# A change to a kernel

A Trainium2 kernel in raw Bass. Each change is traced through the code before it is run; then its result is given, and at the end why.

## The inputs

From the reference program:

~~~python
kernel_name = 'mk_gps_d1_gnn_r8_e74e28'
~~~

The reference program's inputs, by name, type and shape:

~~~text
x: float32 [6250, 256]
src: int32 [106250]
dst: int32 [106250]
edge_attr_16: float32 [106250, 16]
L0_gnn_W1: float32 [256, 256]
L0_gnn_b1: float32 [256]
L0_gnn_W2: float32 [256, 256]
L0_gnn_b2: float32 [256]
L0_gnn_eps: float32 [1]
L0_mix_wq: float32 [256, 256]
L0_mix_bq: float32 [256]
L0_mix_wk: float32 [256, 256]
L0_mix_bk: float32 [256]
L0_mix_wv: float32 [256, 256]
L0_mix_bv: float32 [256]
L0_mix_wo: float32 [256, 256]
L0_mix_bo: float32 [256]
L0_ffn_router_w: float32 [8, 256]
L0_ffn_w1: float32 [8, 256, 256]
L0_ffn_b1: float32 [8, 256]
L0_ffn_w2: float32 [8, 256, 256]
L0_ffn_b2: float32 [8, 256]
~~~

## The kernel

This version passes the check below. Parts that the changes do not touch are left out, as marked.

~~~python
from contextlib import ExitStack
import concourse.bass as bass
from concourse import mybir
F32 = mybir.dt.float32
F32R = mybir.dt.float32r
F16 = mybir.dt.float16
I32 = mybir.dt.int32
U32 = mybir.dt.uint32
ALU = mybir.AluOpType
ACT = mybir.ActivationFunctionType
AX_X = mybir.AxisListType.X
P = 128
D = 256
KH = D // P
N = 6250
NE = 8
HD = 32
TILES = -(-N // P)
LAST_ROWS = N - (TILES - 1) * P
SUPER = 2
STEPS = -(-TILES // SUPER)
E = 106250
J = 18
CUTS = 3
JC = J // CUTS
SEG = J * P
MAX_EXTRA = -(-E // SEG) - 1
CHUNKS = -(-E // (P * 32)) * 32
EDGES = CHUNKS * P + (MAX_EXTRA + 1) * SEG
NO_NODE = TILES * P
TABLE_SCALE = 2048.0
LN_EPS = 1e-5
NORM_EPS = 1e-6
LB = 8
LBATCHES = (TILES - 1) // LB
LN_GROUPS = [(0, 8), (8, 16), (16, 32), (32, TILES)]
LN_MOST = max(b - a for a, b in LN_GROUPS)
MAGIC = 0x5F3759DF
G_CHAIN = 32
CTL_CHUNKS = 7
CTL_CHAIN = CTL_CHUNKS + 12
PASSES = ((0, 0), (0, 1), (1, 0))
class Count:
    def __init__(self, sem, per):
        self.sem, self.per = sem, per
    def wait(self, eng, step, k):
        value = step * self.per + k
        if isinstance(value, int) and value <= 0:
            return
        eng.wait_ge(self.sem, value)
class Chain:
    def __init__(self, sem, per):
        self.sem, self.per, self.step, self.k = sem, per, 0, 0
    def begin(self, step):
        self.step, self.k = step, 0
    def inc(self, ins):
        ins.then_inc(self.sem, 1)
        self.k += 1
    def wait(self, eng):
        eng.wait_ge(self.sem, self.step * self.per + self.k)
def rows_of(tile):
    return LAST_ROWS if isinstance(tile, int) and tile == TILES - 1 else P
def tiles_of(step):
    return TILES - SUPER * step if isinstance(step, int) and step == STEPS - 1 else SUPER
def gps_layer(nc, x_d, src_d, dst_d, w, out_d):
    with ExitStack() as ctx:
        def sb(name, shape, dt=F32):
            return ctx.enter_context(nc.sbuf_tensor(name, shape, dt))
        def sem(name):
            return ctx.enter_context(nc.semaphore(name))
        xn_d = nc.dram_tensor("xn_scratch", [N, D], F32).ap()
        table_d = nc.dram_tensor("table_scratch", [N, 2 * D], F16).ap()
        ctl_d = nc.dram_tensor("control_scratch", [TILES, 2], I32).ap()
        rest_d = nc.dram_tensor("rest_scratch", [TILES * P, D], F32).ap()
        with nc.sbuf_tensor("lx", [P, TILES, D], F32) as lx:
# ... lines 76 to 109 left out
        most = sb("most", [1, 1], I32)
        area = sb("area", [P, 5120])
        tokT = sb("tokT", [P, 2, 2, KH, 2 * P], F32R)
        def two(n, k=512):
            return area[:, n:n + k]
        def view(n):
            return two(n).rearrange("p (t c) -> p t c", t=2)
# ... lines 117 to 127 left out
        d_cur = ring32[:, 0:CHUNKS].bitcast(I32)
        d_next = ring32[:, CHUNKS:2 * CHUNKS].bitcast(I32)
        d_bad = ring32[:, 2 * CHUNKS:3 * CHUNKS]
        d_last = ring32[0:TILES, 3 * CHUNKS:4 * CHUNKS].bitcast(I32)
        d_row = ring32[0:TILES, 4 * CHUNKS:4 * CHUNKS + 2 * P].bitcast(I32).rearrange("p (n c) -> p n c", n=2)
        seg_ends = ring32[0:TILES, 4 * CHUNKS + 2 * P:4 * CHUNKS + 2 * P + MAX_EXTRA]
        ltab0 = 4 * CHUNKS + 2 * P + 64
        ltab = ring32[:, ltab0:ltab0 + 2 * LB * D].bitcast(F16).rearrange("p (b t h c) -> p b t h c", b=2, t=LB, h=2)
        lstat = sb("lstat", [P, TILES, 6])
        lmv = sb("lmv", [P, LN_MOST, 2])
        lv = sb("lv", [P, LN_MOST])
        lt = sb("lt", [P, LN_MOST])
        lrs = sb("lrs", [P, TILES])
        lnm = sb("lnm", [P, TILES])
        cs = sb("cs", [P, 16])
        ctl_i = sb("ctl_i", [P, 2], I32)
        row_i = sb("row_i", [P, 2], I32)
        ksm = sb("ksm", [P, KH, P // HD])
        ksum = sb("ksum", [P, KH])
# ... lines 147 to 177 left out
        bank = [ctx.enter_context(nc.psum_tensor(f"bank{i}", [P, 512], F32)) for i in range(8)]
# ... lines 179 to 181 left out
        s_bias, s_wload, s_wo = sem("bias_loaded"), [sem("weights_loaded0"), sem("weights_loaded1")], sem("wo_loaded")
        s_whi, s_wlo, s_wlo2 = sem("weight_hi"), sem("weight_lo"), sem("weight_lo_late")
        s_const, s_bprep = sem("constants"), sem("biases_prepared")
        s_dst, s_ctlchain, s_viol = sem("dst_loaded"), sem("control_chain"), sem("violations_summed")
        s_ctlo, s_ctl, s_most = sem("control_stored"), sem("control_loaded"), sem("control_complete")
# ... lines 187 to 189 left out
        s_xst = [sem(f"xn_stored{b}") for b in range(LBATCHES + 1)]
# ... lines 191 to 193 left out
        s_mt, s_mhi, s_mlo = sem("mix_transposed"), sem("mix_hi"), sem("mix_lo")
# ... lines 195 to 209 left out
        def count(name, per):
            return Count(sem(name), per)
# ... lines 212 to 233 left out
        def rows(s):
            return P if tiles_of(s) == SUPER else LAST_ROWS
        def super_rows(dram, s):
            if tiles_of(s) == 1:
                return dram[s * SUPER * P:N, :]
            return dram[bass.ds(s * (SUPER * P), SUPER * P), :].rearrange("(t p) c -> p t c", p=P)
        def super_buf(buf, s):
            return buf[0:LAST_ROWS, 0, :] if tiles_of(s) == 1 else buf
        def cut(buf, s):
            return buf[0:rows(s), 0:tiles_of(s)]
        def tokens(buf, s):
            return buf[:, :, 0:(SUPER * P if tiles_of(s) == SUPER else LAST_ROWS)]
        def halves(b):
            return b[:, :].rearrange("p (t c) -> p t c", t=2)
        ORDER = ["trans", "split", "l1 0", "gelu 0", "hot 0 0", "combT", "combcopy", "q", "loadxn", "qexp", "l1 1",
# ... lines 249 to 254 left out
        STAGE = {"a": ("loadxa", "hot", "agg", "h"), "p": ("loadxn",),
# ... lines 256 to 258 left out
        STAGE = {key: stage for stage, keys in STAGE.items() for key in keys}
        AHEAD = {"a": 1, "p": 1, "g": 0, "m": -1}
        LOOP_FROM = 2
        BESIDE_STEPS = 2
        TURNS = (STEPS - 1 - AHEAD["a"] - LOOP_FROM) // 2
        def main_program(eng, stage_fn):
            def step(n, u):
                for name in ORDER:
                    key, *arg = name.split()
                    ahead = AHEAD[STAGE[key]]
                    s = n + ahead
                    if isinstance(n, int) and not (BESIDE_STEPS if STAGE[key] == "a" else 0) <= s < STEPS:
                        continue
                    stage_fn(key, s, [int(n) for n in arg], (u + ahead) % 2)
# ... lines 273 to 276 left out
                    step(turn * 2 + (LOOP_FROM + b), b)
            for n in range(LOOP_FROM + 2 * TURNS, STEPS + 1):
                step(n, n % 2)
        weights = [([w["wk"], w["wv"]], "kv"), ([w["wq"], w["wg1"]], "q1"), ([w["wg2"]], "g2")]
        weights += [([w["we1"][e], w["we2"][e]], e) for e in (NE - 1, *range(NE - 1))]
        PIECES = [0]
        for sources, _ in weights:
            PIECES.append(PIECES[-1] + len(sources))
        EARLY_W = 3
        BESIDE = {1: ["w 3 0"], 3: ["w 3 1"]}
        for n in range(EARLY_W + 1, len(weights)):
            freed = LB * (n - EARLY_W)
            for i in range(2):
                BESIDE.setdefault(min(freed + 2 * i, TILES - 1), []).append(f"w {n} {i}")
        for j, names in {6: ["loadxa 0", "hot 0 0"], 13: ["agg 0 0"], 14: ["hot 0 1"], 23: ["agg 0 1", "loadxa 1"],
                         24: ["hot 1 0"], 33: ["agg 1 0"], 34: ["hot 1 1"], 43: ["agg 1 1"]}.items():
            BESIDE[j] = BESIDE.get(j, []) + names
        def mix_program(eng, tile_fn, weight_fn, stage_fn):
            def hook(j):
                for name in BESIDE.get(j, []):
                    key, *arg = name.split()
                    n = int(arg[0])
                    if key == "w":
                        weight_fn(n, int(arg[1]))
                    elif key == "loadxa":
                        stage_fn(key, n, [], n % 2)
                    else:
                        for part in range(CUTS):
                            stage_fn(key, n, [int(arg[1]), part], n % 2)
                        if key == "agg":
                            stage_fn("h", n, [int(arg[1])], n % 2)
            for j in range(TILES):
                tile_fn(j, j % 2)
                hook(j)
        def pair_program(eng, tile_fn, start=0):
            for u in range(start, 2):
                tile_fn(u, 0, u)
            with eng.Fori(1, TILES // 2) as r:
                for u in range(2):
                    tile_fn(r * 2 + u, r, u)
            for tile in range(TILES // 2 * 2, TILES):
                tile_fn(tile, tile // 2, tile % 2)
        def ln_tiles(b):
            return min(LB * (b + 1), TILES)
        def ln_batch(dram, b):
            if b == LBATCHES:
                return dram[b * LB * P:N, :]
            return dram[b * LB * P:(b + 1) * LB * P, :].rearrange("(t p) c -> p t c", p=P)
        def ln_x(b):
            return lx[0:LAST_ROWS, LB * b, :] if b == LBATCHES else lx[:, LB * b:LB * (b + 1), :]
        def beyond(j, k=TILES):
            return isinstance(j, int) and j >= k
        def wait_tile(eng, s, value):
            if not (isinstance(value, int) and value <= 0):
                eng.wait_ge(s, value)
        def parts(n, part):
            key = weights[n][1]
            if key == "kv":
                dst = [wkv[:, part, :, 0:D], wkv[:, part, :, D:2 * D]]
            elif key == "q1":
                dst = [wq[:, part], wg1[:, part]]
            elif key == "g2":
                dst = [wg2[:, part]]
            else:
                dst = [we1[:, part, key], we2[:, part, key]]
            return [(d, stage_w[:, n % 2, i * KH:(i + 1) * KH, :]) for i, d in enumerate(dst)]
        def staged(n):
            return [(source.rearrange("(k p) n -> p k n", p=P), stage_w[:, n % 2, i * KH:(i + 1) * KH, :])
                    for i, source in enumerate(weights[n][0])]
        def loaded_pieces(n):
            return sum(PIECES[i + 1] - PIECES[i] for i in range(n % 2, n + 1, 2))
        block = ctx.enter_context(nc.Block())
        @block.sync
        def _(sp):
            def load_w(n):
                if n >= 2:
                    sp.wait_ge(s_wlo, PIECES[n - 1])
                for source, to in staged(n):
                    sp.dma_start(to, source).then_inc(s_wload[n % 2], 16)
            for half in range(2):
                cut_ = slice(half * LB // 2, (half + 1) * LB // 2)
                sp.dma_start(lx[:, cut_, :], ln_batch(x_d, 0)[:, cut_]).then_inc(s_lx[half], 16)
            sp.dma_start(ln_x(1), ln_batch(x_d, 1)).then_inc(s_lx[2], 16)
            sp.dma_start(d_cur, dst_d[0:P * CHUNKS].rearrange("(p c) -> p c", p=P)).then_inc(s_dst, 16)
            sp.dma_start(d_next, dst_d[1:P * CHUNKS + 1].rearrange("(p c) -> p c", p=P)).then_inc(s_dst, 16)
            sp.dma_start(d_last, w["last_dst"].broadcast_to([TILES, CHUNKS])).then_inc(s_dst, 16)
            for b in range(2, LBATCHES):
                sp.dma_start(ln_x(b), ln_batch(x_d, b)).then_inc(s_lx[b + 1], 16)
            sp.wait_ge(s_lzero, 1)
            sp.dma_start(ln_x(LBATCHES), ln_batch(x_d, LBATCHES)).then_inc(s_lx[LBATCHES + 1], 16)
            load_w(0)
            for b in range(LBATCHES + 1):
                last = b == LBATCHES
                sp.wait_ge(s_llo, ln_tiles(b))
                rows16 = ltab[0:LAST_ROWS, b % 2, 0].rearrange("p h c -> p (h c)") if last else \
                    ltab[:, b % 2].rearrange("p t h c -> p t (h c)")
                sp.dma_start(ln_batch(table_d, b), rows16).then_inc(s_lout[b % 2], 16)
                if b == 1:
                    load_w(1)
                elif b == 2:
                    load_w(2)
                elif b == 3:
                    sp.wait_ge(s_ctlchain, CTL_CHAIN)
                    sp.dma_start(ctl_d, ctl_i[0:TILES, :]).then_inc(s_ctlo, 16)
                    sp.wait_ge(s_ctlo, 16)
                    sp.dma_start(control[:, :, :], ctl_d.rearrange("(o t) c -> o t c", o=1)).then_inc(s_ctl, 16)
            sp.wait_ge(s_most, 1)
            def start_of(tile):
                return sp.value_load(control[0:1, tile, 0:1] if isinstance(tile, int) else control[0:1, bass.ds(tile, 1), 0],
                                     min_val=0, max_val=E)
            def segment(dram, start):
                return dram[bass.ds(start, SEG)].rearrange("(p j) -> p j", p=P)
            extra = sp.value_load(most[0:1, 0:1], min_val=0, max_val=MAX_EXTRA)
            def table_complete():
                for b in range(2):
                    sp.wait_ge(s_lout[b], 16 * len(range(b, LBATCHES + 1, 2)))
                sp.sem_inc(s_table, 1)
            with sp.If(extra > 0):
# ... lines 395 to 399 left out
                with sp.Fori(0, extra) as k:
                    with sp.Fori(0, TILES) as tile:
                        start = start_of(tile)
                        sp.dma_start(idx_stage[:, 0, :], segment(src_d, start + (k * SEG + SEG))).then_inc(s_xidx, 16)
                        sp.dma_start(dst_stage[:, 0, :], segment(dst_d, start + (k * SEG + SEG))).then_inc(s_xdst, 16)
                        sp.dma_start(xa[:, 0, :], rest_d[bass.ds(tile * P, P), :]).then_inc(s_xbase, 16)
                        sp.wait_ge(s_xadd, 1)
# ... lines 407 to 409 left out
                        sp.sem_clear(s_xout)
            def indices(tile, r, u):
                start = start_of(tile)
                if not (isinstance(r, int) and r == 0):
                    sp.wait_ge(s_gath[u], r * (16 * J))
                    sp.sem_inc(s_gate, 1)
                    sp.wait_ge(c_rel.sem, tile - 1)
                    sp.sem_inc(s_gate, 1)
                sp.dma_start(idx_stage[:, u, :], segment(src_d, start)).then_inc(s_idx[u], 16)
                sp.dma_start(dst_stage[:, u, :], segment(dst_d, start)).then_inc(s_dstl[u], 16)
            sp.sem_inc(s_rest, 1)
            for tile in range(2):
                indices(tile, 0, tile)
            with sp.If(extra < 1):
                table_complete()
            sp.wait_ge(s_lxn, TILES)
            for b in range(LBATCHES + 1):
                sp.dma_start(ln_batch(xn_d, b), ln_x(b)).then_inc(s_xst[b], 16)
                if b == 1:
                    load_w(EARLY_W)
            load_w(EARLY_W + 1)
            sp.dma_start(wo[:, :, :], w["wo"].rearrange("(k p) n -> p k n", p=P)).then_inc(s_wo, 16)
            pair_program(sp, indices, 2)
        @block.gpsimd
        def _(pool):
            pool.memset(lx[:, TILES - 1, :], 0.0).then_inc(s_lzero, 1)
            for u in range(2):
                pool.memset(vf[:, u, :, P:P + 2], 1.0).then_inc(s_kv1, 1)
            pool.memset(ident[:, :], 0.0).then_inc(s_const, 1)
            pool.memset(headmask[:, :], 0.0).then_inc(s_const, 1)
            pool.memset(ones[:, :], 1.0).then_inc(s_const, 1)
            pool.iota(tile_base[:, :], [[P, TILES]], base=0, channel_multiplier=0,
# ... lines 442 to 457 left out
            def weight_lo(n):
                pool.wait_ge(s_whi, PIECES[n + 1])
                for (lo, whole), (hi, _) in zip(parts(n, 1), parts(n, 0)):
                    pool.tensor_tensor(out=lo, in0=whole, in1=hi.bitcast(F32), op=ALU.subtract).then_inc(s_wlo, 1)
            def table_lo(tile):
                t, b = tile % LB, tile // LB
                pool.wait_ge(s_lhi, tile + 1)
                pool.tensor_tensor(out=ltab[:, b % 2, t, 1, :], in0=lx[:, tile, :], in1=ltab[:, b % 2, t, 0, :],
                                   op=ALU.subtract).then_inc(s_llo, 1)
            for tile in range(TILES):
                table_lo(tile)
                if tile == 2 * LB - 1:
                    pool.wait_ge(s_ctlchain, CTL_CHUNKS)
                    for n in range(2):
                        pool.indirect_dma_start(
                            out=d_row[:, n, :], out_offset=None, in_=dst_d[0:(CHUNKS + 1) * P].rearrange("(c p) -> c p", p=P),
                            in_offset=bass.IndirectOffsetOnAxis(ap=row_i[0:TILES, n:n + 1].bitcast(U32), axis=0),
                            bounds_check=CHUNKS, oob_is_err=False).then_inc(s_row[n], 16)
                elif tile == 3 * LB - 1:
                    weight_lo(0)
                elif tile == 5 * LB - 1:
                    weight_lo(1)
            weight_lo(2)
            def gather(u, j, landed):
                pool.indirect_dma_start(
                    out=ring[:, u, j, :].bitcast(F32), out_offset=None, in_=table_d.bitcast(F32),
                    in_offset=bass.IndirectOffsetOnAxis(ap=idx_stage[:, u, j:j + 1].bitcast(U32), axis=0)).then_inc(landed, 16)
            pool.wait_ge(s_table, 1)
            pool.wait_ge(s_most, 1)
            extra = pool.value_load(most[0:1, 0:1], min_val=0, max_val=MAX_EXTRA)
            with pool.If(extra > 0):
# ... lines 489 to 494 left out
            def gathers(tile, r, u):
                pool.wait_ge(s_idx[u], r * 16 + 16)
                if not isinstance(r, int):
                    pool.sem_inc(s_grant, 1)
                if not (isinstance(r, int) and r == 0):
                    pool.wait_ge(c_agg.sem, tile - 1)
                    if not isinstance(r, int):
                        pool.sem_inc(s_grant, 1)
                for j in range(J):
                    gather(u, j, s_gath[u])
            pair_program(pool, gathers)
        @block.scalar
        def _(act):
            act.dma_start(bkv[:, 0, :], w["bk"].broadcast_to([P, D])).then_inc(s_bias, 16)
            act.dma_start(bkv[:, 1, :], w["bv"].broadcast_to([P, D])).then_inc(s_bias, 16)
            act.dma_start(bout[:, :], w["bg2"].broadcast_to([P, D])).then_inc(s_bias, 16)
            act.dma_start(bout2[:, :], w["bo"].broadcast_to([P, D])).then_inc(s_bias, 16)
            act.dma_start(bq[:, :], w["bq"]).then_inc(s_bias, 16)
            act.dma_start(bg1[:, :], w["bg1"]).then_inc(s_bias, 16)
            act.dma_start(be1[:, :, :], w["be1"]).then_inc(s_bias, 16)
            act.dma_start(be2[:, :], w["be2"]).then_inc(s_bias, 16)
            act.dma_start(eps1[:, :], w["eps"].broadcast_to([P, 1])).then_inc(s_bias, 16)
            act.dma_start(wr_f[:, :, :], w["wr"]).then_inc(s_bias, 16)
            def weight_hi(n):
                act.wait_ge(s_wload[n % 2], 16 * loaded_pieces(n))
                for hi, whole in parts(n, 0):
                    act.activation(hi, whole, ACT.Copy).then_inc(s_whi, 1)
            def weight_beside(n, i):
                act.wait_ge(s_wload[n % 2], 16 * loaded_pieces(n))
                if n > EARLY_W and i == 0:
                    b = n - EARLY_W - 1
                    act.wait_ge(s_mt, ln_tiles(b))
                    act.wait_ge(s_xst[b], 16)
                hi, whole = parts(n, 0)[i]
                act.activation(hi, whole, ACT.Copy).then_inc(s_whi, 1)
                if EARLY_W < n < len(weights) - 1 and i == 0:
                    act.wait_ge(s_wlo2, PIECES[n] - PIECES[EARLY_W])
                    for source, to in staged(n + 1):
                        act.dma_start(to, source).then_inc(s_wload[(n + 1) % 2], 16)
            def table_hi(tile):
                t, b = tile % LB, tile // LB
                if t == 0 and b >= 2:
                    act.wait_ge(s_lout[b % 2], 16 * (b // 2))
                act.wait_ge(s_lxn, tile + 1)
                act.activation(ltab[:, b % 2, t, 0, :], lx[:, tile, :], ACT.Copy).then_inc(s_lhi, 1)
            for n, (first, stop) in enumerate(LN_GROUPS):
                act.wait_ge(s_lrs, n + 1)
                for tile in range(first, stop):
                    act.activation(lx[:, tile, :], lx[:, tile, :], ACT.Identity,
                                   bias=lnm[:, tile:tile + 1], scale=lrs[:, tile:tile + 1]).then_inc(s_lxn, 1)
                    if tile > first:
                        table_hi(tile - 1)
                    if tile == 3 * LB - 2:
                        weight_hi(0)
                    elif tile == 5 * LB - 2:
                        weight_hi(1)
                table_hi(stop - 1)
            weight_hi(2)
            act.wait_ge(s_bias, 160)
            act.activation(wr[:, 0], wr_f[:, :, :], ACT.Copy).then_inc(s_wrs, 1)
            def split_mix(j, u):
                r = rows_of(j)
                act.wait_ge(s_mt, j + 1)
                wait_tile(act, s_kvp, j - 1)
                act.activation(mxT[:, u, 0, :, 0:r], halves(ps_mt[u])[:, :, 0:r], ACT.Copy,
                               scale=1.0 / TABLE_SCALE).then_inc(s_mhi, 1)
            def mix_tile(j, u):
                if not beyond(j + 2):
                    split_mix(j + 2, u)
                r = rows_of(j)
                act.wait_ge(s_kb, j + 1)
                wait_tile(act, s_kf, j - 1)
                act.activation(kr[0:r, u, :], kb[0:r, u, :], ACT.Relu, scale=-1.0).then_inc(s_kr, 1)
                act.wait_ge(s_kr, j + 1)
                act.activation(kr[0:r, u, :], kr[0:r, u, :], ACT.Exp, scale=-1.0).then_inc(s_ke, 1)
                wait_tile(act, s_kva, j - 1)
                act.activation(vf[0:r, u, :, 0:P], halves(ps_kvp[u])[0:r, 1, :].rearrange("p (k c) -> p k c", k=KH),
                               ACT.Copy).then_inc(s_vf, 1)
            def stage(key, s, arg, v):
                i = arg[0] if arg else None
                if key == "loadxn":
                    c_tx.wait(act, s, 0)
                    act.dma_start(super_buf(xn2, s), super_rows(xn_d, s)).then_inc(c_xn2.sem, 16)
                elif key == "loadxa":
                    if isinstance(s, int) and s == 0:
                        act.wait_ge(s_table, 1)
                        act.wait_ge(s_rest, 1)
                        act.wait_ge(s_xst[0], 16)
                        stage("loadxn", 0, [], 0)
                    c_h.wait(act, s, 0)
# ... lines 585 to 588 left out
                elif key == "gelu":
# ... lines 590 to 595 left out
                    c_l2.wait(act, s, i - 1)
                    act.activation(tokens(gT[:, i % 2, 0], s), tokens(halves(ps_l1[i % 2]), s), ACT.Copy).then_inc(c_ghi.sem, 1)
                elif key == "store" and not (isinstance(s, int) and s == 0):
                    c_add.wait(act, s, 0)
                    act.dma_start(super_rows(out_d, s - 1), super_buf(acc[:, 1 - v], s - 1)).then_inc(c_out.sem, 16)
                elif key == "combcopy":
                    c_ct.wait(act, s, 1)
                    n = SUPER * P if tiles_of(s) == SUPER else LAST_ROWS
                    act.activation(combT[:, 0:n], ps_l2[1][0:NE, 0:n], ACT.Copy).then_inc(c_ctc.sem, 1)
                elif key == "split":
                    c_x1.wait(act, s, 0)
# ... lines 607 to 609 left out
                    act.activation(tokens(xT[:, 0], s), tokens(halves(ps_g[0]), s), ACT.Copy,
                                   scale=1.0 / TABLE_SCALE).then_inc(c_xhi.sem, 1)
                    c_th.wait(act, s, 1)
                    c_w1.wait(act, s, 0)
                    act.activation(tokens(hT[:, 0], s), tokens(halves(ps_g[1]), s), ACT.Copy,
                                   scale=1.0 / TABLE_SCALE).then_inc(c_hhi.sem, 1)
                elif key == "qexp":
                    c_q.wait(act, s, 1)
# ... lines 618 to 624 left out
                elif key == "relu":
# ... lines 626 to 631 left out
                    c_o.wait(act, s, 0)
                    act.activation(tokens(rTs[:, 0], s), tokens(halves(ps_g[0]), s), ACT.Copy).then_inc(c_rhi.sem, 1)
                elif key == "spread":
                    c_nr.wait(act, s, 1)
                    r, nt = rows(s), tiles_of(s)
                    act.activation(ex[0:r, 0:nt].rearrange("p t (h c) -> p (t h) c", c=HD),
                                   rn8[0:r, 0:nt].rearrange("p t k h -> p (t k h)").rearrange("p (h o) -> p h o", o=1).broadcast_to(
                                       [r, nt * D // HD, HD]), ACT.Copy).then_inc(c_nx.sem, 1)
                elif key == "qsplit":
                    c_qs.wait(act, s, 1)
# ... lines 642 to 674 left out
        def _(pe):
# ... lines 676 to 678 left out
            def chunk_sum(u, j):
                return pe.matmul(ps_agg[:, :], onehot[:, u, j, :], ring[:, u, j, :], start=j == 0, stop=j == J - 1)
# ... lines 681 to 691 left out
            def transposes_mix(j, u):
                r = rows_of(j)
                wait_tile(pe, s_mlo, j - 1)
                for k in range(KH):
                    last = pe.transpose(halves(ps_mt[u])[:, k, 0:r], lx[0:r, j, k * P:(k + 1) * P], ident[0:r, 0:r])
                last.then_inc(s_mt, 1)
# ... lines 698 to 710 left out
            def accumulate_mix(j, u):
                r = rows_of(j)
                pe.wait_ge(s_kf, j + 1)
                pe.wait_ge(s_vf, j + 1)
                for k in range(KH):
                    last = pe.matmul(ps_kva[k][:, 0:P + 1], kf[0:r, u, k * P:(k + 1) * P], vf[0:r, u, k, 0:P + 1],
                                     start=isinstance(j, int) and j == 0, stop=isinstance(j, int) and j == TILES - 1,
                                     skip_group_check=True)
                last.then_inc(s_kva, 1)
            def mix_tile(j, u):
                late = isinstance(j, int) and j < 2
                if not beyond(j + 2) and not late:
                    transposes_mix(j + 2, u)
                project_mix(j, u)
                if late:
                    transposes_mix(j + 2, u)
                if not (isinstance(j, int) and j < 2):
                    accumulate_mix(j - 2, u)
            def product_T(bank_, weight, act_parts, s):
                for half in range(KH):
                    n = 0
                    for wp, ap in PASSES:
                        for k in range(KH):
                            last = pe.matmul(tokens(halves(bank_), s)[:, half], weight[:, wp, k, half * P:(half + 1) * P],
                                             tokens(act_parts[:, ap], s)[:, k], start=n == 0,
                                             stop=n == len(PASSES) * KH - 1, skip_group_check=True)
                            n += 1
                return last
            def product(bank_, pairs, s, t):
                r = rows(s)
                n = 0
                for act_parts, weight in pairs:
                    for wp, ap in PASSES:
                        for k in range(KH):
                            last = pe.matmul(halves(bank_)[0:r, t, :], act_parts[:, ap, k, t * P:t * P + r],
                                             weight[:, wp, k, :], start=n == 0,
                                             stop=n == len(pairs) * len(PASSES) * KH - 1, skip_group_check=True)
                            n += 1
                return last
            def transposes(bank_, src, s, ready=None):
                r = rows(s)
                for t in range(tiles_of(s)):
                    if ready:
                        ready.wait(pe, s, t + 1)
                    for k in range(KH):
                        last = pe.transpose(halves(bank_)[:, k, t * P:t * P + r], src[0:r, t, k * P:(k + 1) * P],
                                            ident[0:r, 0:r])
                return last
            def stage(key, s, arg, v):
# ... lines 760 to 847 left out
                elif key == "agg" and i < tiles_of(s):
# ... lines 849 to 853 left out
                    for j in range(part * JC, (part + 1) * JC):
                        last = chunk_sum(i, j)
                    if part == CUTS - 1:
                        last.then_inc(c_agg.sem, 1)
            pe.wait_ge(s_wlo, PIECES[1])
            pe.wait_ge(s_kv1, 2)
            pe.wait_ge(s_lxn, TILES)
            transposes_mix(0, 0)
            transposes_mix(1, 1)
            mix_program(pe, mix_tile, lambda n, i: None, stage)
            for j in range(TILES - 2, TILES):
                accumulate_mix(j, j % 2)
            pe.wait_ge(s_kvx, 3)
            for k in range(KH):
                last = pe.transpose(ps_g[0][:, k * P:(k + 1) * P], kvm[:, k, :], ident[:, :])
            last.then_inc(s_kvy, 1)
            pe.wait_ge(s_kvx, 6)
            pe.wait_ge(s_wo, 16)
            for k in range(KH):
                last = pe.matmul(halves(ps_g[1])[:, k, :], kvmT[:, k, :], wo[:, k, :], start=True, stop=True)
            last.then_inc(s_kvy, 1)
            pe.wait_ge(s_wlo, PIECES[EARLY_W])
            pe.wait_ge(s_wlo2, PIECES[-1] - PIECES[EARLY_W])
            pe.wait_ge(s_wrs, 2)
            pe.wait_ge(s_kvx, 7)
            main_program(pe, stage)
        @block.vector
        def _(dve):
            def rsqrt(v, y, t, inc, wait):
                inc(dve.tensor_scalar(y.bitcast(I32), v.bitcast(I32), 1, None, ALU.logical_shift_right))
                wait()
                inc(dve.tensor_scalar(y.bitcast(I32), y.bitcast(I32), -1.0, float(MAGIC), ALU.mult, ALU.add))
                for _ in range(3):
                    wait()
                    inc(dve.tensor_tensor(t, y, y, ALU.mult))
                    wait()
                    inc(dve.scalar_tensor_tensor(out=t, in0=t, scalar=-0.5, in1=v, op0=ALU.mult, op1=ALU.mult))
                    wait()
                    inc(dve.scalar_tensor_tensor(out=y, in0=t, scalar=1.5, in1=y, op0=ALU.add, op1=ALU.mult))
                wait()
            def small_values():
                dve.wait_ge(s_bias, 160)
                dve.tensor_tensor(bout[:, :], bout[:, :], bout2[:, :], ALU.add).then_inc(s_bprep, 1)
                dve.wait_ge(s_bprep, 1)
                dve.memset(bout2[:, :], 0.0).then_inc(s_bprep, 1)
                dve.tensor_scalar(nbq[:, :], bq[:, :], -1.0, None, ALU.mult).then_inc(s_bprep, 1)
                dve.tensor_scalar(bq1[:, :], bq[:, :], 1.0, None, ALU.add).then_inc(s_bprep, 1)
                dve.tensor_scalar(eps1[:, :], eps1[:, :], 1.0, None, ALU.add).then_inc(s_bprep, 1)
                dve.wait_ge(s_bprep, 5)
                dve.tensor_copy(own_scale[:, :], eps1[:, :]).then_inc(s_bprep, 1)
# ... lines 904 to 916 left out
            chain, stats_left = [0], []
            def l_inc(ins):
                ins.then_inc(s_lchain, 1)
                chain[0] += 1
            def l_wait():
                if stats_left:
                    tile_stats(stats_left.pop(0))
                dve.wait_ge(s_lchain, chain[0])
            T = TILES
            def control_chunks():
                dve.wait_ge(s_dst, 48)
                dve.wait_ge(s_const, 9 + P // HD)
                dve.tensor_tensor(d_bad, d_next, d_cur, ALU.is_lt).then_inc(s_ctlchain, 1)
                dve.wait_ge(s_ctlchain, 1)
                dve.tensor_reduce(cs[:, 4:5], d_bad, AX_X, ALU.add).then_inc(s_ctlchain, 1)
                dve.wait_ge(s_ctlchain, 2)
                for n in range(2):
                    dve.tensor_scalar(d_bad[0:T, :], d_last, cs[0:T, n:n + 1], None, ALU.is_lt).then_inc(s_ctlchain, 1)
                    dve.wait_ge(s_ctlchain, 3 + 2 * n)
                    dve.tensor_reduce(cs[0:T, 5 + n:6 + n], d_bad[0:T, :], AX_X, ALU.add).then_inc(s_ctlchain, 1)
                    dve.wait_ge(s_ctlchain, 4 + 2 * n)
                dve.tensor_copy(row_i[0:T, :], cs[0:T, 5:7]).then_inc(s_ctlchain, 1)
            def control_edges():
                k = CTL_CHUNKS
                for n in range(2):
                    dve.wait_ge(s_row[n], 16)
                    dve.tensor_scalar(d_bad[0:T, 0:P], d_row[:, n, :], cs[0:T, n:n + 1], None, ALU.is_lt).then_inc(s_ctlchain, 1)
                    dve.wait_ge(s_ctlchain, k + 1)
                    dve.tensor_reduce(cs[0:T, 7 + n:8 + n], d_bad[0:T, 0:P], AX_X, ALU.add).then_inc(s_ctlchain, 1)
                    dve.wait_ge(s_ctlchain, k + 2)
                    k += 2
                dve.scalar_tensor_tensor(out=cs[0:T, 9:11], in0=cs[0:T, 5:7], scalar=float(P), in1=cs[0:T, 7:9],
                                         op0=ALU.mult, op1=ALU.add).then_inc(s_ctlchain, 1)
                dve.wait_ge(s_viol, 1)
                dve.tensor_scalar(cs[0:T, 11:12], ps_g[2][0:T, 0:1], 0.5, None, ALU.is_lt).then_inc(s_ctlchain, 1)
                dve.wait_ge(s_ctlchain, k + 2)
                dve.tensor_tensor(cs[0:T, 12:13], cs[0:T, 10:11], cs[0:T, 9:10], ALU.subtract).then_inc(s_ctlchain, 1)
                dve.tensor_tensor(ctl_i[0:T, 0:1], cs[0:T, 9:10], cs[0:T, 11:12], ALU.mult).then_inc(s_ctlchain, 1)
                dve.wait_ge(s_ctlchain, k + 4)
                dve.tensor_scalar(d_bad[0:T, 0:MAX_EXTRA], seg_ends, cs[0:T, 12:13], None, ALU.is_lt).then_inc(s_ctlchain, 1)
                dve.wait_ge(s_ctlchain, k + 5)
                dve.tensor_reduce(cs[0:T, 13:14], d_bad[0:T, 0:MAX_EXTRA], AX_X, ALU.add).then_inc(s_ctlchain, 1)
                dve.wait_ge(s_ctlchain, k + 6)
                dve.scalar_tensor_tensor(out=cs[0:T, 14:15], in0=cs[0:T, 13:14], scalar=float(-MAX_EXTRA), in1=cs[0:T, 11:12],
                                         op0=ALU.add, op1=ALU.mult).then_inc(s_ctlchain, 1)
                dve.wait_ge(s_ctlchain, k + 7)
                dve.tensor_scalar(ctl_i[0:T, 1:2], cs[0:T, 14:15], float(MAX_EXTRA), None, ALU.add).then_inc(s_ctlchain, 1)
                assert k + 8 == CTL_CHAIN
            def control_most():
                dve.wait_ge(s_ctl, 16)
                dve.tensor_reduce(most[0:1, 0:1], control[0:1, :, 1], AX_X, ALU.max).then_inc(s_most, 1)
            def tile_stats(tile):
                if tile % LB == 0 or tile == LB // 2:
                    dve.wait_ge(s_lx[tile // LB + (tile > 0)], 16)
                dve.bn_stats(lstat[:, tile, :], lx[:, tile, :]).then_inc(s_lstat, 1)
            def scales(first, stop):
                nt = stop - first
                dve.wait_ge(s_lstat, stop)
                for t in range(nt):
                    l_inc(dve.bn_aggr(lmv[:, t, :], lstat[:, first + t, :]))
                l_wait()
                l_inc(dve.tensor_scalar(lv[:, 0:nt], lmv[:, 0:nt, 1], LN_EPS, TABLE_SCALE ** -2, ALU.add, ALU.mult))
                l_wait()
                rsqrt(lv[:, 0:nt], lrs[:, first:stop], lt[:, 0:nt], l_inc, l_wait)
                dve.scalar_tensor_tensor(out=lnm[:, first:stop], in0=lmv[:, 0:nt, 0], scalar=-1.0, in1=lrs[:, first:stop],
                                         op0=ALU.mult, op1=ALU.mult).then_inc(s_lrs, 1)
            between = {0: [control_chunks], 1: [control_edges], 3: [control_most, small_values]}
            for tile in range(*LN_GROUPS[0]):
                tile_stats(tile)
            for n, (first, stop) in enumerate(LN_GROUPS):
                if n + 1 < len(LN_GROUPS):
                    stats_left += range(*LN_GROUPS[n + 1])
                scales(first, stop)
                while stats_left:
                    tile_stats(stats_left.pop(0))
                for step in between.get(n, []):
# ... lines 993 to 995 left out
            def relative(u, tile):
                return dve.tensor_scalar(dst_rel[:, u, :], dst_stage[:, u, :],
                                         tile_base[:, tile:tile + 1] if isinstance(tile, int) else tile_base[:, bass.ds(tile, 1)],
                                         None, ALU.subtract)
            def onehots(u, c, n):
                for j in range(c, c + n):
                    last = dve.tensor_scalar(onehot[:, u, j, :], iota_h[:, :], dst_rel[:, u, j:j + 1], None, ALU.is_equal)
                return last
            def sum_part(part, r):
                return ps_agg[0:r, part * D:(part + 1) * D]
            extra = dve.value_load(most[0:1, 0:1], min_val=0, max_val=MAX_EXTRA)
            with dve.If(extra > 0):
                with dve.Fori(0, extra):
                    with dve.Fori(0, TILES) as tile:
                        dve.wait_ge(s_xdst, 16)
                        dve.sem_clear(s_xdst)
                        relative(0, tile).then_inc(s_xchain, 1)
                        dve.wait_ge(s_xchain, 1)
                        onehots(0, 0, J).then_inc(s_xhot, 1)
                        dve.wait_ge(s_xsum, 1)
                        dve.sem_clear(s_xsum)
                        dve.wait_ge(s_xbase, 16)
                        dve.sem_clear(s_xbase)
                        dve.tensor_tensor(xa[:, 0, :], sum_part(0, P), xa[:, 0, :], ALU.add).then_inc(s_xchain, 1)
                        dve.wait_ge(s_xchain, 2)
                        dve.sem_clear(s_xchain)
                        dve.tensor_tensor(xa[:, 0, :], sum_part(1, P), xa[:, 0, :], ALU.add).then_inc(s_xadd, 1)
                dve.memset(own_scale[:, :], 1.0).then_inc(s_bprep, 1)
            def weight_beside(n, i):
                dve.wait_ge(s_whi, PIECES[n] + i + 1)
                lo, whole = parts(n, 1)[i]
                dve.tensor_tensor(lo, whole, parts(n, 0)[i][0].bitcast(F32), ALU.subtract).then_inc(s_wlo2, 1)
            def split_mix(j, u):
                r = rows_of(j)
                dve.wait_ge(s_mhi, j + 1)
                dve.scalar_tensor_tensor(out=mxT[:, u, 1, :, 0:r], in0=halves(ps_mt[u])[:, :, 0:r], scalar=1.0 / TABLE_SCALE,
                                         in1=mxT[:, u, 0, :, 0:r].bitcast(F32), op0=ALU.mult,
                                         op1=ALU.subtract).then_inc(s_mlo, 1)
            def mix_tile(j, u):
                r = rows_of(j)
                dve.wait_ge(s_kvp, j + 1)
                wait_tile(dve, s_kf, j - 1)
                dve.tensor_tensor(kb[0:r, u, :], ps_kvp[u][0:r, 0:D], bkv[0:r, 0, :], ALU.add).then_inc(s_kb, 1)
                if not beyond(j + 2):
                    split_mix(j + 2, u)
                if not (isinstance(j, int) and j == 0):
                    features_mix(j - 1, 1 - u)
            def features_mix(j, u):
                r = rows_of(j)
                dve.wait_ge(s_ke, j + 1)
                wait_tile(dve, s_kva, j - 1)
                dve.scalar_tensor_tensor(out=kf[0:r, u, :], in0=kb[0:r, u, :], scalar=0.0, in1=kr[0:r, u, :],
                                         op0=ALU.max, op1=ALU.add).then_inc(s_kf, 1)
            gchain = Chain(s_gchain, G_CHAIN)
            def gate():
                dve.sem_inc(s_gate, 1)
            def lo_part(parts_, whole, s):
                return dve.tensor_tensor(tokens(parts_[:, 1], s), tokens(whole, s), tokens(parts_[:, 0], s).bitcast(F32), ALU.subtract)
            def stage(key, s, arg, v):
                i = arg[0] if arg else None
                r, nt = rows(s), tiles_of(s)
# ... lines 1057 to 1065 left out
                elif key == "h" and i < nt:
                    c_xa.wait(dve, s, 16)
                    if i == 0:
                        gate()
                        with dve.If(extra > 0):
                            c_rest.wait(dve, s, 16)
                            dve.scalar_tensor_tensor(out=cut(xa, s), in0=cut(xa, s), scalar=eps1[0:r, 0:1], in1=cut(h[v], s),
                                                     op0=ALU.mult, op1=ALU.add).then_inc(c_xr.sem, 1)
                            c_xr.wait(dve, s, 1)
                            gate()
                    c_th.wait(dve, s, -1)
                    c_agg.wait(dve, s, i + 1)
                    dve.scalar_tensor_tensor(out=h[v][0:r, i, :], in0=xa[0:r, i, :], scalar=own_scale[0:r, 0:1],
                                             in1=sum_part(0, r), op0=ALU.mult, op1=ALU.add).then_inc(c_hp.sem, 1)
                    c_hp.wait(dve, s, i + 1)
                    dve.tensor_tensor(h[v][0:r, i, :], sum_part(1, r), h[v][0:r, i, :], ALU.add).then_inc(c_h.sem, 1)
# ... lines 1082 to 1084 left out
                elif key == "add":
                    c_l2.wait(dve, s, i + 1)
                    c_accb.wait(dve, s, 1) if i == 0 else c_add.wait(dve, s, i)
                    for t in range(nt):
                        last = dve.scalar_tensor_tensor(out=acc[0:r, v, t, :], in0=halves(ps_l2[i % 2])[0:r, t, :],
# ... lines 1090 to 1173 left out
                    def over(ap, n):
                        return ap[0:r, 0:nt].rearrange("p (t o) -> p t o", o=1).broadcast_to([r, nt, n])
# ... lines 1176 to 1216 left out
def kernel(x, src, dst, edge_attr_16, L0_gnn_W1, L0_gnn_b1, L0_gnn_W2, L0_gnn_b2, L0_gnn_eps, L0_mix_wq, L0_mix_bq,
# ... lines 1218 to 1222 left out
    def columns(v):
        return np.ascontiguousarray(np.asarray(v).reshape(-1, KH, P).transpose(2, 0, 1))
# ... lines 1225 to 1240 left out
    aps = {k: nc.dram_tensor(f"in_{k}", list(a.shape), mybir.dt.from_np(a.dtype), kind="ExternalInput").ap()
           for k, a in arrays.items()}
    out = nc.dram_tensor("out", [N, D], F32, kind="ExternalOutput").ap()
# ... lines 1244 to 1247 left out
~~~

## The check

Each version is built for the chip and then run in the instruction-level simulator with its race detector on. The run must end, and the outputs must be finite and agree with the reference within bounds. A version can fail by a data race, a semaphore race, a deadlock, NaN or inf, wrong values, a read of memory that it has not written, or a refusal by the build. The simulator fills memory that was never written with NaN and refuses most reads of bytes that still belong to an earlier tile. The race detector takes semaphore waits and drains, with what follows from them, as order. Queue order serves between TensorE's matmuls and transposes, except in the row-tile case below; on another engine it does not order a compute instruction's write after an earlier compute instruction's read, whatever the distance. It also counts as data races, when nothing orders them, two engines on one PSUM bank and 32-partition quadrant, reads included; two matmuls from different row tiles of one tiling mode into one bank and quadrant; and two Pool instructions in which different Q7 cores both read or both write the same 16 partitions, the cores being counted from each operand's start partition. A wait on an engine's compute instruction covers its earlier compute instructions. Most reads of SBUF or PSUM bytes last written under another tensor's name are refused, padding included.

## Change 1, to the kernel above

~~~diff
--- before.py
+++ after.py
@@ -134,7 +134,7 @@
         ltab0 = 4 * CHUNKS + 2 * P + 64
         ltab = ring32[:, ltab0:ltab0 + 2 * LB * D].bitcast(F16).rearrange("p (b t h c) -> p b t h c", b=2, t=LB, h=2)
         lstat = sb("lstat", [P, TILES, 6])
-        lmv = sb("lmv", [P, LN_MOST, 2])
+        lmv = sb("lmv", [P, TILES, 2])
         lv = sb("lv", [P, LN_MOST])
         lt = sb("lt", [P, LN_MOST])
         lrs = sb("lrs", [P, TILES])
@@ -283,21 +283,20 @@
         for sources, _ in weights:
             PIECES.append(PIECES[-1] + len(sources))
         EARLY_W = 3
-        BESIDE = {1: ["w 3 0"], 3: ["w 3 1"]}
-        for n in range(EARLY_W + 1, len(weights)):
-            freed = LB * (n - EARLY_W)
+        BESIDE = {6: ["loadxa 0", "hot 0 0"], 13: ["agg 0 0"], 14: ["hot 0 1"], 23: ["agg 0 1", "loadxa 1"],
+                  24: ["hot 1 0"], 33: ["agg 1 0"], 34: ["hot 1 1"], 43: ["agg 1 1"]}
+        for n in range(EARLY_W, len(weights)):
             for i in range(2):
-                BESIDE.setdefault(min(freed + 2 * i, TILES - 1), []).append(f"w {n} {i}")
-        for j, names in {6: ["loadxa 0", "hot 0 0"], 13: ["agg 0 0"], 14: ["hot 0 1"], 23: ["agg 0 1", "loadxa 1"],
-                         24: ["hot 1 0"], 33: ["agg 1 0"], 34: ["hot 1 1"], 43: ["agg 1 1"]}.items():
-            BESIDE[j] = BESIDE.get(j, []) + names
+                at = max(1, LB * (n - EARLY_W)) + 2 * i
+                for key, j in (("hi", at), ("lo", at + 2)) + ((("load", at + 3),) if i == 1 else ()):
+                    BESIDE.setdefault(min(j, TILES - 1), []).append(f"{key} {n} {i}")
         def mix_program(eng, tile_fn, weight_fn, stage_fn):
             def hook(j):
                 for name in BESIDE.get(j, []):
                     key, *arg = name.split()
                     n = int(arg[0])
-                    if key == "w":
-                        weight_fn(n, int(arg[1]))
+                    if key in ("hi", "lo", "load"):
+                        weight_fn(key, n, int(arg[1]))
                     elif key == "loadxa":
                         stage_fn(key, n, [], n % 2)
                     else:
@@ -308,10 +307,10 @@
             for j in range(TILES):
                 tile_fn(j, j % 2)
                 hook(j)
-        def pair_program(eng, tile_fn, start=0):
+        def pair_program(eng, tile_fn, start=0, loop_from=1):
             for u in range(start, 2):
                 tile_fn(u, 0, u)
-            with eng.Fori(1, TILES // 2) as r:
+            with eng.Fori(loop_from, TILES // 2) as r:
                 for u in range(2):
                     tile_fn(r * 2 + u, r, u)
             for tile in range(TILES // 2 * 2, TILES):
@@ -357,13 +356,13 @@
                 cut_ = slice(half * LB // 2, (half + 1) * LB // 2)
                 sp.dma_start(lx[:, cut_, :], ln_batch(x_d, 0)[:, cut_]).then_inc(s_lx[half], 16)
             sp.dma_start(ln_x(1), ln_batch(x_d, 1)).then_inc(s_lx[2], 16)
-            sp.dma_start(d_cur, dst_d[0:P * CHUNKS].rearrange("(p c) -> p c", p=P)).then_inc(s_dst, 16)
-            sp.dma_start(d_next, dst_d[1:P * CHUNKS + 1].rearrange("(p c) -> p c", p=P)).then_inc(s_dst, 16)
-            sp.dma_start(d_last, w["last_dst"].broadcast_to([TILES, CHUNKS])).then_inc(s_dst, 16)
             for b in range(2, LBATCHES):
                 sp.dma_start(ln_x(b), ln_batch(x_d, b)).then_inc(s_lx[b + 1], 16)
             sp.wait_ge(s_lzero, 1)
             sp.dma_start(ln_x(LBATCHES), ln_batch(x_d, LBATCHES)).then_inc(s_lx[LBATCHES + 1], 16)
+            sp.dma_start(d_cur, dst_d[0:P * CHUNKS].rearrange("(p c) -> p c", p=P)).then_inc(s_dst, 16)
+            sp.dma_start(d_next, dst_d[1:P * CHUNKS + 1].rearrange("(p c) -> p c", p=P)).then_inc(s_dst, 16)
+            sp.dma_start(d_last, w["last_dst"].broadcast_to([TILES, CHUNKS])).then_inc(s_dst, 16)
             load_w(0)
             for b in range(LBATCHES + 1):
                 last = b == LBATCHES
@@ -375,7 +374,7 @@
                     load_w(1)
                 elif b == 2:
                     load_w(2)
-                elif b == 3:
+                elif b == 4:
                     sp.wait_ge(s_ctlchain, CTL_CHAIN)
                     sp.dma_start(ctl_d, ctl_i[0:TILES, :]).then_inc(s_ctlo, 16)
                     sp.wait_ge(s_ctlo, 16)
@@ -422,14 +421,16 @@
                 indices(tile, 0, tile)
             with sp.If(extra < 1):
                 table_complete()
+            load_w(EARLY_W)
+            load_w(EARLY_W + 1)
             sp.wait_ge(s_lxn, TILES)
             for b in range(LBATCHES + 1):
+                wait_tile(sp, s_mt, LB * b - LB // 2)
                 sp.dma_start(ln_batch(xn_d, b), ln_x(b)).then_inc(s_xst[b], 16)
-                if b == 1:
-                    load_w(EARLY_W)
-            load_w(EARLY_W + 1)
+                if b in (2, 3):
+                    indices(b, 1, b % 2)
             sp.dma_start(wo[:, :, :], w["wo"].rearrange("(k p) n -> p k n", p=P)).then_inc(s_wo, 16)
-            pair_program(sp, indices, 2)
+            pair_program(sp, indices, 2, 2)
         @block.gpsimd
         def _(pool):
             pool.memset(lx[:, TILES - 1, :], 0.0).then_inc(s_lzero, 1)
@@ -466,14 +467,14 @@
                                    op=ALU.subtract).then_inc(s_llo, 1)
             for tile in range(TILES):
                 table_lo(tile)
-                if tile == 2 * LB - 1:
+                if tile == 3 * LB + 2:
                     pool.wait_ge(s_ctlchain, CTL_CHUNKS)
                     for n in range(2):
                         pool.indirect_dma_start(
                             out=d_row[:, n, :], out_offset=None, in_=dst_d[0:(CHUNKS + 1) * P].rearrange("(c p) -> c p", p=P),
                             in_offset=bass.IndirectOffsetOnAxis(ap=row_i[0:TILES, n:n + 1].bitcast(U32), axis=0),
                             bounds_check=CHUNKS, oob_is_err=False).then_inc(s_row[n], 16)
-                elif tile == 3 * LB - 1:
+                elif tile == 4 * LB - 1:
                     weight_lo(0)
                 elif tile == 5 * LB - 1:
                     weight_lo(1)
@@ -519,18 +520,19 @@
                 act.wait_ge(s_wload[n % 2], 16 * loaded_pieces(n))
                 for hi, whole in parts(n, 0):
                     act.activation(hi, whole, ACT.Copy).then_inc(s_whi, 1)
-            def weight_beside(n, i):
-                act.wait_ge(s_wload[n % 2], 16 * loaded_pieces(n))
-                if n > EARLY_W and i == 0:
-                    b = n - EARLY_W - 1
-                    act.wait_ge(s_mt, ln_tiles(b))
-                    act.wait_ge(s_xst[b], 16)
-                hi, whole = parts(n, 0)[i]
-                act.activation(hi, whole, ACT.Copy).then_inc(s_whi, 1)
-                if EARLY_W < n < len(weights) - 1 and i == 0:
-                    act.wait_ge(s_wlo2, PIECES[n] - PIECES[EARLY_W])
-                    for source, to in staged(n + 1):
-                        act.dma_start(to, source).then_inc(s_wload[(n + 1) % 2], 16)
+            def weight_beside(key, n, i):
+                if key == "hi":
+                    act.wait_ge(s_wload[n % 2], 16 * loaded_pieces(n))
+                    if n > EARLY_W and i == 0:
+                        b = n - EARLY_W - 1
+                        act.wait_ge(s_mt, ln_tiles(b))
+                        act.wait_ge(s_xst[b], 16)
+                    hi, whole = parts(n, 0)[i]
+                    act.activation(hi, whole, ACT.Copy).then_inc(s_whi, 1)
+                elif key == "load" and n + 2 < len(weights):
+                    act.wait_ge(s_wlo2, PIECES[n + 1] - PIECES[EARLY_W])
+                    for source, to in staged(n + 2):
+                        act.dma_start(to, source).then_inc(s_wload[n % 2], 16)
             def table_hi(tile):
                 t, b = tile % LB, tile // LB
                 if t == 0 and b >= 2:
@@ -544,7 +546,7 @@
                                    bias=lnm[:, tile:tile + 1], scale=lrs[:, tile:tile + 1]).then_inc(s_lxn, 1)
                     if tile > first:
                         table_hi(tile - 1)
-                    if tile == 3 * LB - 2:
+                    if tile == 4 * LB - 2:
                         weight_hi(0)
                     elif tile == 5 * LB - 2:
                         weight_hi(1)
@@ -860,7 +862,7 @@
             pe.wait_ge(s_lxn, TILES)
             transposes_mix(0, 0)
             transposes_mix(1, 1)
-            mix_program(pe, mix_tile, lambda n, i: None, stage)
+            mix_program(pe, mix_tile, lambda key, n, i: None, stage)
             for j in range(TILES - 2, TILES):
                 accumulate_mix(j, j % 2)
             pe.wait_ge(s_kvx, 3)
@@ -973,14 +975,14 @@
                 nt = stop - first
                 dve.wait_ge(s_lstat, stop)
                 for t in range(nt):
-                    l_inc(dve.bn_aggr(lmv[:, t, :], lstat[:, first + t, :]))
+                    l_inc(dve.bn_aggr(lmv[:, first + t, :], lstat[:, first + t, :]))
                 l_wait()
-                l_inc(dve.tensor_scalar(lv[:, 0:nt], lmv[:, 0:nt, 1], LN_EPS, TABLE_SCALE ** -2, ALU.add, ALU.mult))
+                l_inc(dve.tensor_scalar(lv[:, 0:nt], lmv[:, first:stop, 1], LN_EPS, TABLE_SCALE ** -2, ALU.add, ALU.mult))
                 l_wait()
                 rsqrt(lv[:, 0:nt], lrs[:, first:stop], lt[:, 0:nt], l_inc, l_wait)
-                dve.scalar_tensor_tensor(out=lnm[:, first:stop], in0=lmv[:, 0:nt, 0], scalar=-1.0, in1=lrs[:, first:stop],
+                dve.scalar_tensor_tensor(out=lnm[:, first:stop], in0=lmv[:, first:stop, 0], scalar=-1.0, in1=lrs[:, first:stop],
                                          op0=ALU.mult, op1=ALU.mult).then_inc(s_lrs, 1)
-            between = {0: [control_chunks], 1: [control_edges], 3: [control_most, small_values]}
+            between = {2: [control_chunks], 3: [small_values, control_edges, control_most]}
             for tile in range(*LN_GROUPS[0]):
                 tile_stats(tile)
             for n, (first, stop) in enumerate(LN_GROUPS):
@@ -1021,7 +1023,9 @@
                         dve.sem_clear(s_xchain)
                         dve.tensor_tensor(xa[:, 0, :], sum_part(1, P), xa[:, 0, :], ALU.add).then_inc(s_xadd, 1)
                 dve.memset(own_scale[:, :], 1.0).then_inc(s_bprep, 1)
-            def weight_beside(n, i):
+            def weight_beside(key, n, i):
+                if key != "lo":
+                    return
                 dve.wait_ge(s_whi, PIECES[n] + i + 1)
                 lo, whole = parts(n, 1)[i]
                 dve.tensor_tensor(lo, whole, parts(n, 0)[i][0].bitcast(F32), ALU.subtract).then_inc(s_wlo2, 1)
~~~

### Trace

1. Hunks in order.
- `lmv` grows from `[P, LN_MOST, 2]` to `[P, TILES, 2]`.
- `BESIDE` splits "w" into "hi", "lo" and "load", and `hook` passes the key.
- `pair_program` gains `loop_from`.
- SP: the three `s_dst` loads move behind the `lx` loads, and the control store moves from b==3 to b==4.
- SP: `load_w(3)` and `load_w(4)` move before the `s_lxn` wait. The xn stores wait on `s_mt`, `indices(2)` and `indices(3)` sit among them, and the loop starts at r=2.
- Pool: the row gather moves to tile 26 and `weight_lo(0)` to tile 31.
- ACT: `weight_beside` is rewritten, and `weight_hi(0)` moves to tile 30.
- PE: the lambda takes three arguments.
- DVE: `lmv` is indexed by tile, `between` changes, and `weight_beside` acts on "lo" only.

2. Sizes. TILES=49, LAST_ROWS=106, LBATCHES=6 and LN_MOST=17. `lmv` goes from 136 to 392 bytes per partition, so growth is 256 bytes. The total cannot be formed from the printed lines.

3. With `between[0]` and `between[1]` empty, does any DVE write overtake a read? `scales` makes 13 `l_wait` calls: one after `bn_aggr`, one after `tensor_scalar`, and 11 in `rsqrt`. Group 1 has 8 stats tiles, all issued inside group 0's waits and so before the `lnm` instruction. `dve.wait_ge(s_lstat, 16)` therefore does not cover that `lnm` read of `lmv`. In the old shape `lmv[:, t, :]` would now be overwritten unordered. The new code writes `lmv[:, first + t, :]`, tiles 8..15, disjoint from 0..7. `lv` and `lt` are reused, but their last reads are inside `rsqrt`, whose final `wait()` covers them. `lrs` and `lnm` are sliced per group. The enlarged buffer closes this.

4. Control order. `control_chunks` runs after group 2's scales and waits `s_dst` 48. SP issues those loads after only `s_lzero`, which Pool gives first. It raises `s_ctlchain` to 7. Pool at tile 26 has needed `s_lhi` 27, hence `s_lrs` 3, which precedes `control_chunks`. No cycle. DVE then scales group 3, with no Pool dependency, and runs `small_values`, `control_edges` (waits `s_row`, `s_viol`) and `control_most`.

5. Lines 904 to 916, after `small_values`, are left out. PE needs `s_wrs` 2 while ACT gives one after `weight_hi(2)`, so DVE may wait for ACT there. Can ACT get that far before control ends? `table_hi(48)` has b=6 and waits `s_lout[0]` 48: batches 0, 2 and 4. SP stores batch 4 before it waits `CTL_CHAIN` at b==4. `table_hi(40)` waits `s_lout[1]` 32: batches 1 and 3. `weight_hi(2)` needs `load_w(2)`, issued at b==2. With the control wait still at b==3 this could have been a cycle; at b==4 it is not.

6. `load_w(2)` waits `s_wlo` 2, now given only after Pool tile 31. SP is held there after storing batch 2. Pool reaching 31 needs `table_hi(31)`: b=3, its gate `s_lout[1]` 16 is batch 1, already stored. ACT's `weight_hi(0)` at tile 30 needs `load_w(0)`, issued before the loop. Pool gives `s_wlo` 2 and SP goes on. `weight_lo(1)` at 39 matches `weight_hi(1)` at 38, with `load_w(1)` from b==1.

7. Does the later DVE read of `ps_g[2]` in `control_edges` meet PE's mix writes on a shared bank? The bank naming and PE lines 676 to 691 are left out. The printed kernel has PE take part in the `extra` path through `s_xsum`, and that requires the count in `most`, published by `s_most` after `control_edges`. That suggests PE is held until then, but the line is unseen, so it carries some residual risk.

8. Early loads. PIECES = 0,2,4,5,7,9,...,21. `load_w(3)` waits `s_wlo` 4 and `load_w(4)` waits 5, so slots 1 and 0 are free. `weight_lo(2)` precedes Pool's `s_table` wait, and SP has already run `table_complete` on the no-extra path. No cycle.

9. Hooks for weights. n=3: hi at 1 and 3, lo at 3 and 5, load at 6. n=4: hi 8, 10; lo 10, 12; load 13. n=8: hi 40, 42; lo 42, 44; load 45. n=9 and n=10 all fall on 48, hi before lo. Load at n=3 fetches 5 after `s_wlo2` 2; at n=8 it fetches 10 after `PIECES[9]-PIECES[3]` = 12, exactly the lo parts of 3..8. Each load reuses slot n%2 after both DVE reads, which themselves waited on ACT's `s_whi`. `s_wload[n % 2]` has no older load in flight, since hi waited for the full count, as the Trainium skill's "DMA: Bandwidth & Descriptors" demands for shared completion counts.

10. Expert weights over `lx`. The hi of n=4 waits `s_mt` 8 and `s_xst[0]`; n=10 waits `s_mt` 49 and `s_xst[6]`. DVE's later lo write follows `s_whi`, so it inherits both orders. The total lo count is 16, matching PE's final wait.

11. xn stores. Waits are -4 (skipped), 4, 12, 20, 28, 36, 44. ACT needs `s_xst[b]` at hook 8(b+1), by which time `s_mt` can already exceed each value. After b=2, `indices(2, 1, 0)` waits `s_gath[0]` 288 and `c_rel` 1, from hot 0 0 at hook 6. After b=3, `indices(3, 1, 1)` waits `c_rel` 2, from hook 14. ACT's hook 16 needs `s_xst[1]`, stored earlier; hook 24 needs `s_xst[2]`, issued before `indices(2)`. Hook 24's hot 1 0 needs tile 2's destinations, reached at `s_mt` 12; hook 34 needs tile 3's, at 20. PE's aggs at 33 and 43 then find their gathers. Nothing waits on a later trip.

12. Loop bounds: SP does tiles 0,1, then 2,3, then r=2..23 (tiles 4..47), then tile 48. None is repeated or missed. Pool keeps r from 1, waiting `s_idx[0]` 32 for tile 2, which SP supplies. The reads of xn during mix touch tiles 0..3 in batch 0, guarded by `s_xst[0]`; ACT later waits all seven stores before the main program.

13. `value_load(most...)` on DVE follows lines 993 to 995, which are left out. With `control_most` now last, its ordering depends on a wait there; not guessed at.

14. Weighing: no cycle, lost load or unordered reuse appears in the printed lines. The riskiest new access is group 1's `bn_aggr` write, closed by `lmv[:, first + t, :]`; next come DVE's late `ps_g[2]` read and the `most` load, whose deciding lines are unseen. The forecast is a pass, with a race as the residual.

Verdict before the run: it passes the check (chance of passing: 80 in 100).

### Result

The version failed with a data race.

~~~text
RaceCondition: Single-core race (core 0)
READ(most) without proper synchronization with prior op WRITE(most) which is DVE instruction #176, but this READ is only synchronized with DVE instructions through #175.
Prior Instruction I-6324 : DVE TensorReduce wait:S[control_loaded]>=16 out=[dt.int32@most_set:[[1, 1], [1, 1]]] in=[dt.int32@control_set+1:[[98, 1], [2, 49]]] op=AluOpType.max axis=AxisListType.X  update:S[control_complete]++1
Current Instruction I-6328 : DVE TensorLoad out=[R[DVE_tmp_load_most_6327]] in=[dt.int32@most_set:[[1, 1], [1, 1]]] 
~~~

## Why change 1 failed

Another version passed the same check. Against the failing version:

~~~diff
--- before.py
+++ after.py
@@ -1005,6 +1005,7 @@
                 return last
             def sum_part(part, r):
                 return ps_agg[0:r, part * D:(part + 1) * D]
+            dve.wait_ge(s_most, 1)
             extra = dve.value_load(most[0:1, 0:1], min_val=0, max_val=MAX_EXTRA)
             with dve.If(extra > 0):
                 with dve.Fori(0, extra):
~~~

The message names the pair: DVE's `tensor_reduce` into `most` and DVE's own register load of `most`, with nothing between that waits for the reduce.

The change replaced `3: [control_most, small_values]` with `3: [small_values, control_edges, control_most]`. Before, `small_values` ran after `control_most`. Its `dve.wait_ge(s_bprep, 1)` and `dve.wait_ge(s_bprep, 5)` wait on later DVE compute instructions, and a wait on an engine's compute instruction covers its earlier compute instructions, the reduce included. Now the reduce comes last. It raises `s_most`, but DVE reaches `extra = dve.value_load(most[0:1, 0:1], ...)` with order only through #175, while the write is #176.

The deciding rule is the check's: queue order on DVE does not order this write and read. The repair's `dve.wait_ge(s_most, 1)` waits on the reduce's own increment. It is a real cure.

A chip could be harmed. The Trainium skill's VectorE page says program order and DRAIN do not make a same-engine read after write safe, and its PSUM page says the sequencer waits only for dispatch. A stale count could send DVE into the `extra` path without SP and Pool; this is not run.

The trace in hindsight. Step 13 is the place that went wrong. It says of the load "its ordering depends on a wait there; not guessed at", and step 14 still forecast a pass at 80. It saw that `control_most` is last but never asked what had protected the load before.

The printed code shows that: the two `s_bprep` waits in `small_values` formerly followed the reduce. SP and Pool both print `wait_ge(s_most, 1)` before their loads, while none is printed for DVE. The reordering thus removed the only visible protection, which deserved more weight than the `ps_g[2]` read. Omitted lines could in principle have held a wait, so strong suspicion rather than certainty was available.

A smaller slip is in step 11: "ACT needs `s_xst[b]` at hook 8(b+1)" fails for b=6, where `min(j, TILES - 1)` gives 48, not 56. The conclusion is unaffected.

To carry over. When helper calls on one engine are reordered, list the self-waits inside each and check which earlier writes they happened to cover. A register load of a value that the same engine has just computed needs a wait from which that producer's completion follows, such as one on that producer or on a later compute instruction of that engine, or an explicit drain.
